# A change to a kernel

A Trainium2 kernel in raw Bass. Each change is traced through the code before it is run; then its result is given, and at the end why.

## The inputs

From the reference program:

~~~python
kernel_name = 'mk_gps_d2_gnn_r16_b4cb25'
~~~

The reference program's inputs, by name, type and shape:

~~~text
x: float32 [6250, 256]
src: int32 [106250]
dst: int32 [106250]
L0_gnn_W: float32 [256, 8, 32]
L0_gnn_att_src: float32 [8, 32]
L0_gnn_att_dst: float32 [8, 32]
L0_gnn_bias: float32 [256]
L0_mix_Wqkv: float32 [768, 256]
L0_mix_ln1_g: float32 [256]
L0_mix_ln1_b: float32 [256]
L0_mix_W1: float32 [256, 256]
L0_mix_b1: float32 [256]
L0_mix_W2: float32 [256, 256]
L0_mix_b2: float32 [256]
L0_mix_ln2_g: float32 [256]
L0_mix_ln2_b: float32 [256]
L0_ffn_router_w: float32 [8, 256]
L0_ffn_w1: float32 [8, 256, 256]
L0_ffn_b1: float32 [8, 256]
L0_ffn_w2: float32 [8, 256, 256]
L0_ffn_b2: float32 [8, 256]
L1_gnn_W1: float32 [4, 64, 256]
L1_gnn_a1: float32 [4, 128]
L1_gnn_W2: float32 [256, 256]
L1_gnn_a2: float32 [512]
L1_mix_W_qkv: float32 [256, 768]
L1_mix_b_qkv: float32 [768]
L1_mix_W_out: float32 [256, 256]
L1_mix_b_out: float32 [256]
L1_ffn_W1: float32 [256, 1024]
L1_ffn_b1: float32 [1024]
L1_ffn_Wg: float32 [1024, 8]
L1_ffn_bg: float32 [8]
L1_ffn_Wd: float32 [8, 1024, 256]
L1_ffn_bd: float32 [8, 256]
~~~

## The kernel

This version passes the check below. Parts that the changes do not touch are left out, as marked.

~~~python
from contextlib import ExitStack
import numpy as np
import concourse.bass as bass
from concourse import mybir
F32 = mybir.dt.float32
I32 = mybir.dt.int32
U32 = mybir.dt.uint32
BF16 = mybir.dt.bfloat16
ALU = mybir.AluOpType
ACT = mybir.ActivationFunctionType
AX = mybir.AxisListType
N = 6250
NB = 49
NP = NB * 128
LAST = N - 48 * 128
E = 106250
NT = 832
NS = NT + 48
NSP = 896
NW = 37
BIG = 1e30
ENGINES = ("sync", "scalar", "vector", "tensor", "gpsimd")
class Queues:
    def __init__(self, nc, ctx):
        self.nc, self.ctx = nc, ctx
        self.q = {e: [] for e in ENGINES}
        self.n_sems = 0
        self.sem = {}
        self.count = {}
        self.dmas = []
        self.phase("p")
    def new_sem(self, name):
        self.n_sems += 1
        return self.ctx.enter_context(self.nc.semaphore(f"{name}_{self.n_sems}"))
    def phase(self, name, engines=ENGINES):
        for e in engines:
            self.sem[e] = self.new_sem(f"{name}_{e}")
            self.count[e] = 0
    def op(self, eng, fns, *waits):
        if not isinstance(fns, (list, tuple)):
            fns = [fns]
        self.count[eng] += 1
        self.q[eng].append(([w for w in waits if w], fns, self.sem[eng], 1))
        return (self.sem[eng], self.count[eng])
    def free(self, eng, fn):
        self.q[eng].append(([], [fn], None, 0))
    def last(self, eng):
        return (self.sem[eng], self.count[eng]) if self.count[eng] else None
    def dma(self, eng, slot, fn, *waits):
        slot.n += 16
        self.q[eng].append(([w for w in waits if w], [fn], slot.sem, 16))
        return (slot.sem, slot.n)
    def barrier(self, name, *slots, pool=True):
        engines = ENGINES if pool else ENGINES[:-1]
        marks = [self.last(e) for e in engines] + [(s.sem, s.n) for s in slots if s.n]
        for e in engines:
            self.q[e].append(([m for m in marks if m], [], None, 0))
        self.phase(name, engines)
    def play(self, eng, e):
        seen = {}
        for waits, fns, sem, inc in self.q[eng]:
            for s, v in waits:
                if seen.get(id(s), 0) < v:
                    e.wait_ge(s, v)
                    seen[id(s)] = v
            for f in fns:
                r = f(e)
            if inc:
                r.then_inc(sem, inc)
class Slot:
    def __init__(self, Q, name):
        self.sem, self.n = Q.new_sem(name), 0
class Ring:
    def __init__(self, aps):
        self.aps, self.i = aps, 0
        self.freed = [() for _ in aps]
    def get(self):
        k = self.i % len(self.aps)
        self.i += 1
        assert self.freed[k] is not None, "a buffer is still in use"
        w, self.freed[k] = self.freed[k], None
        return k, self.aps[k], w
    def free(self, k, *tokens):
        self.freed[k] = tokens
def pipeline(gens):
    gens, live = list(gens), []
    while gens or live:
        if gens:
            live.append(gens.pop(0))
        for g in list(live):
            try:
                next(g)
            except StopIteration:
                live.remove(g)
class Arena:
    def __init__(self, t, size):
        self.t, self.size, self.at = t, size, 0
    def reset(self, at=0):
        self.at = at
    def take(self, *shape, dt=F32):
        n = int(np.prod(shape))
        words = n if dt in (F32, I32, U32) else (n + 1) // 2
        words += words % 2
        assert self.at + words <= self.size, (self.at, words, self.size)
        v = self.t[:, self.at:self.at + words]
        self.at += words
        if dt != F32:
            v = v.bitcast(dt)
        v = v[:, 0:n]
        if len(shape) == 2:
            v = v.rearrange("p (a b) -> p a b", b=shape[1])
        elif len(shape) == 3:
            v = v.rearrange("p (a b c) -> p a b c", b=shape[1], c=shape[2])
        return v
def program(nc, A, out, debug=None):
    ctx = ExitStack()
    with ctx:
        def sb(name, shape, dt=F32):
            return ctx.enter_context(nc.sbuf_tensor(name, shape, dt))
        Q = Queues(nc, ctx)
        op, dma = Q.op, Q.dma
        X = sb("X", [128, NB, 256])
        ART = sb("AR", [128, 33500])
        AR = Arena(ART, 33500)
        ident = sb("ident", [128, 128])
        iota_n = sb("iota_n", [128, 128])
        iota8 = sb("iota8", [128, 8])
# ... lines 128 to 130 left out
        REL = sb("REL", [128, NSP])
        SRCI = sb("SRCI", [128, NSP], I32)
        HI = sb("HI", [128, NSP])
        WORDS = sb("WORDS", [1, NW], I32)
        iota_p = sb("iota_p", [128, 1])
        ADS = sb("ADS", [128, NB * 8])
        ASS = sb("ASS", [128, NB])
        AD3 = sb("AD3", [128, NB * 32], BF16)
        AS3 = [sb(f"AS3_{i}", [128, NB], BF16) for i in range(3)]
        FAX = sb("FAX", [128, 392])
        rows4 = sb("rows4", [1, 4, 128])
        MV = sb("MV", [128, NB, 2])
        RS = sb("RS", [128, NB])
        BN = sb("BN", [128, 8, 6])
        banks = [ctx.enter_context(nc.psum_tensor(f"ps{i}", [128, 512], F32)) for i in range(8)]
        def scratch(name, shape, dt=F32):
            return nc.dram_tensor(name, shape, dt, kind="Internal").ap()
# ... lines 148 to 153 left out
        D_h = scratch("D_h", (NP, 256))
# ... lines 155 to 159 left out
        slots = [Slot(Q, f"d{i}") for i in range(12)]
        wslots = [Slot(Q, f"w{i}") for i in range(4)]
# ... lines 162 to 164 left out
        ARK = sb("ARK", [128, 256])
        O0 = sb("O0", [128, NB])
        gslots = [Slot(Q, f"g{i}") for i in range(12)]
        def copy_act(o, i):
            return lambda e: e.activation(o, i, ACT.Copy)
        def tt(o, a, b, f):
            return lambda e: e.tensor_tensor(o, a, b, f)
        def ts(o, a, s1, s2, f1, f2=None):
            if f2 is None:
                return lambda e: e.tensor_scalar(o, a, s1, None, f1)
            return lambda e: e.tensor_scalar(o, a, s1, s2, f1, f2)
        def stt(o, a, s, b, f1, f2):
            return lambda e: e.scalar_tensor_tensor(out=o, in0=a, scalar=s, in1=b, op0=f1, op1=f2)
        def rcp(o, i):
            return lambda e: e.reciprocal(o, i)
        def top8(o, i):
            return lambda e: e.max(o, i)
        def top8_at(o, v, i):
            return lambda e: e.max_index(o, v, i)
        def gelu(o, i, b):
            return lambda e: e.activation(o, i, ACT.Gelu, bias=b)
        def cp(o, i):
            return lambda e: e.tensor_copy(o, i)
        def mm(o, l, r, start=True, stop=True):
            return lambda e: e.matmul(o, l, r, start=start, stop=stop)
        def tr(o, i, k=128):
            return lambda e: e.transpose(o, i, ident[0:k, 0:k])
        def chain(*fns):
            t = None
            for f in fns:
                t = op("vector", f, Q.last("vector"))
            return t
        class Loader:
            def __init__(self):
                self.toks = []
            def load(self, o, i):
                s = slots[len(self.toks) % len(slots)]
                self.toks.append(dma("sync", s, lambda e: e.dma_start(o, i), (s.sem, s.n) if s.n else None))
                return self.toks[-1]
        L = Loader()
# ... lines 205 to 303 left out
        def stats():
            for b in range(NB):
                op("vector", (lambda b: lambda e: e.bn_stats(BN[:, b % 8, :], X[:, b, :]))(b), Q.last("vector"))
                op("vector", (lambda b: lambda e: e.bn_aggr(MV[:, b, :], BN[:, b % 8, :]))(b), Q.last("vector"))
        def rstd():
            a = op("scalar", lambda e: e.activation(RS[:, :], MV[:, :, 1], ACT.Sqrt, bias=eps[:, 0:1]), Q.last("vector"))
            return op("vector", lambda e: e.reciprocal(RS[:, :], RS[:, :]), a)
        def ring(n, *shape):
            return Ring([AR.take(*shape) for _ in range(n)])
        def xn_of(o, b):
            return ts(o, X[:, b, :], MV[:, b, 0:1], RS[:, b:b + 1], ALU.subtract, ALU.mult)
        def transposed(src_of, dstT, r_x, r_ps, *w):
            toks = [None] * NB
            def one(b):
                k, xt, fw = r_x.get()
                v = op("vector", src_of(b, xt), *fw, *w)
                yield
                kp, ps, fp = r_ps.get()
                pe = op("tensor", [tr(ps[:, 0:128], xt[:, 0:128]), tr(ps[:, 128:256], xt[:, 128:256])], v, *fp)
                r_x.free(k, pe)
                yield
                a = op("scalar", copy_act(dstT[:, :, 128 * b:128 * b + 128], ps[:, 0:256].rearrange("p (k t) -> p k t", k=2)), pe)
                r_ps.free(kp, a)
                toks[b] = a
            pipeline(one(b) for b in range(NB))
            return toks
        def att_columns(WA, base, W_view, a_src, a_dst, H, L):
            D = 256 // H
            tmp = AR.take(256)
            wb = AR.take(2, 256)
            t = [L.load(wb[:, 0, :], a_src.partition_broadcast(128)), L.load(wb[:, 1, :], a_dst.partition_broadcast(128))]
            r = None
            for k in range(2):
                for n in range(2):
                    op("vector", tt(tmp[:, :], W_view[:, k, 0:256], wb[:, n, :], ALU.mult), *L.toks, Q.last("vector"))
                    r = chain((lambda k, n: lambda e: e.tensor_reduce(WA[:, k, base + n * H:base + (n + 1) * H], tmp[:, :].rearrange("p (h d) -> p h d", h=H), AX.X, ALU.add))(k, n))
            return r
        def tables(XT, toks, WA, H, D_row, D_as, ADS, r_o, r_ps, wslots, *w):
            def one(b):
                kp, ps, fp = r_ps.get()
                pe = op("tensor", [mm(ps[:, 0:256 + 2 * H], XT[:, k, 128 * b:128 * b + 128], WA[:, k, 0:256 + 2 * H], k == 0, k == 1) for k in range(2)], toks[b], *w, *fp)
                yield
                ko, o, fo = r_o.get()
                a = op("scalar", [copy_act(o[:, 0:256 + H], ps[:, 0:256 + H]), copy_act(ADS[:, b * H:b * H + H], ps[:, 256 + H:256 + 2 * H])], pe, *fo)
                r_ps.free(kp, a)
                yield
                s = wslots[b % len(wslots)]
                rows = slice(128 * b, 128 * b + 128)
                t = [dma("sync", s, lambda e: e.dma_start(D_row[rows, :], o[:, 0:256]), a),
                     dma("sync", s, lambda e: e.dma_start(D_as[rows, :], o[:, 256:256 + H]), a)]
                r_o.free(ko, t[-1])
            pipeline(one(b) for b in range(NB))
        def ln_tile(src, dst, g, bb, sm, *w):
            op("vector", lambda e: e.bn_stats(sm[:, 0:6], src), *w, Q.last("vector"))
            v = chain(lambda e: e.bn_aggr(sm[:, 6:8], sm[:, 0:6]))
            yield v
            a = op("scalar", lambda e: e.activation(sm[:, 8:9], sm[:, 7:8], ACT.Sqrt, bias=eps[:, 0:1]), v)
            yield a
            op("vector", lambda e: e.reciprocal(sm[:, 9:10], sm[:, 8:9]), a)
            v = chain(ts(dst, src, sm[:, 6:7], sm[:, 9:10], ALU.subtract, ALU.mult),
                      tt(dst, dst, g, ALU.mult), tt(dst, dst, bb, ALU.add))
            yield v
# ... lines 366 to 386 left out
        EDGE = ART[:, 26332:33500]
        def split3(x, parts, tmp, *w):
            v = op("vector", cp(parts[0], x), *w)
            v = chain(tt(tmp, x, parts[0], ALU.subtract), cp(parts[1], tmp), tt(tmp, tmp, parts[1], ALU.subtract), cp(parts[2], tmp))
            return v
        def place(H, C, J, s):
            return EDGE[:, (s % J * C + s // J) * H:(s % J * C + s // J + 1) * H]
        def gather_scores(H, C, J, D_as):
            toks = []
            for n in range(NSP):
                s = n % C * J + n // C
                g = gslots[n % 12]
                t = dma("gpsimd", g, (lambda s: lambda e: e.indirect_dma_start(
                    out=place(H, C, J, s), out_offset=None, in_=D_as,
                    in_offset=bass.IndirectOffsetOnAxis(ap=SRCI[:, s:s + 1], axis=0)))(s), (g.sem, g.n) if g.n else None)
                toks.append(t)
            return toks
        def onehots(D_t, r_b, r_t, slot0, use, count=NSP // 8):
            def one(q):
                kb, rb, fb = r_b.get()
                sl = slots[slot0 + q % len(r_b.aps)]
                w = dma("sync", sl, lambda e: e.dma_start(rb, D_t[8 * q:8 * q + 8, :].rearrange("s e -> (s e)").partition_broadcast(128)), *fb, (sl.sem, sl.n))
                yield
                kt, st, ft = r_t.get()
                v = op("vector", ts(st, rb, iota_p[:, 0:1], None, ALU.is_equal), w, *ft)
                r_b.free(kb, v)
                yield
                for i in range(8):
                    pe = use(8 * q + i, st[:, 128 * i:128 * i + 128], v)
                r_t.free(kt, pe)
            pipeline(one(q) for q in range(count))
        BY_ROW = 432
        def gnn(H, C, J, slope, D_row, name, gathered):
            W = J * 128
            assert C * H == 128 and C * J == NSP
            YW = 256 + H
            TS = {8: 32, 4: 16, 1: 4}[H]
            AR.reset()
            SC = AR.take(7168)
            B2 = AR.take(7170)
            ADV = SC[:, 0:NSP * H] if H > 1 else SC[:, 1024:1024 + NSP]
            FA = AR.take(7168, dt=BF16)
            FB = AR.take(7168, dt=BF16)
            r_b = Ring([AR.take(1024, dt=BF16) for _ in range(5)])
            r_t = Ring([AR.take(1024, dt=BF16) for _ in range(4)])
            SC, B2w, FA, FB = SC[:, 0:W], B2[:, 0:W], FA[:, 0:W], FB[:, 0:W]
            B1 = EDGE[:, 0:W]
# ... lines 434 to 438 left out
            KW = B2[:, 0:W + 2]
# ... lines 440 to 450 left out
            ASV = None
            if H == 1:
                ASV = SC
# ... lines 454 to 456 left out
                def use(s, st, v):
                    if s % 8 == 0:
                        box["k"], box["ps"], box["w"] = r_p.get()
                    ps = box["ps"]
                    pe = op("tensor", [mm(ps[:, 49 * (s % 8):49 * (s % 8) + 49], st, AS3[n][:, :], n == 0, n == 2) for n in range(3)], v, *box["w"])
                    if s % 8 == 7:
                        op("vector", tt(mk[:, :].rearrange("p (s b) -> p s b", b=49), iota_n[:, 0:49].unsqueeze(1).to_broadcast([128, 8, 49]),
                                        HI[:, s - 7:s + 1].unsqueeze(2).to_broadcast([128, 8, 49]), ALU.is_equal), Q.last("vector"))
                        op("vector", tt(mk[:, :], mk[:, :], ps[:, 0:392], ALU.mult), pe, Q.last("vector"))
                        v = chain((lambda s: lambda e: e.tensor_reduce(ASV[:, s - 7:s + 1], mk[:, :].rearrange("p (s b) -> p s b", b=49), AX.X, ALU.add))(s))
                        r_p.free(box["k"], v)
                    return pe
# ... lines 469 to 477 left out
            PER = 112 // H
# ... lines 479 to 486 left out
                def f(e):
                    return e.matmul(ps[:, 3 * H * i:3 * H * i + 3 * H], st, AD3[:, bass.ds(box[0], 3 * H)] if s < NS else AD3[:, 48 * TS:48 * TS + 3 * H],
                                    start=True, stop=True)
# ... lines 490 to 514 left out
            def segscan(o, x, F, rev):
                d = (lambda ap: ap[:, ::-1]) if rev else (lambda ap: ap)
                end = 0 if rev else W - 1
                scan = lambda init: (lambda e: e.tensor_tensor_scan(d(o), d(F), d(x), init, ALU.add, ALU.max))
                v = chain(lambda e: e.tensor_reduce(sm[:, 1:2], F, AX.X, ALU.min))
                op("vector", scan(-BIG), v, Q.last("scalar"))
                v = chain(cp(sm[:, 0:1], o[:, end:end + 1]))
                pe = op("tensor", [tr(banks[7][0:1, 0:128], sm[:, 0:1]), tr(banks[7][0:1, 128:256], sm[:, 1:2])], v)
                r = lambda i: row[0:1, i, :]
                op("vector", [cp(r(0).rearrange("p (h c) -> p h c", h=H), banks[7][0:1, 0:128].rearrange("p (c h) -> p h c", h=H)),
# ... lines 525 to 527 left out
                ch = r(3).rearrange("p (c h) -> p h c", h=H)
                v = chain(lambda e: e.tensor_tensor_scan(d(r(2)), d(r(1)), d(r(0)), -BIG, ALU.add, ALU.max),
                          cp(ch[:, :, 0:C - 1], hc[:, :, 1:C]) if rev else cp(ch[:, :, 1:C], hc[:, :, 0:C - 1]))
                pe = op("tensor", mm(banks[7][:, 256:257], row[0:1, 3, :], ones[0:1, 0:1]), v)
                op("vector", cp(sm[:, 2:3], banks[7][:, 256:257]), pe)
                return chain(scan(sm[:, 2:3]))
            segscan(B1, SC, FA, False)
            segscan(B2w, B1, FB, True)
            v = chain(tt(SC, SC, B2w, ALU.subtract))
            a = op("scalar", lambda e: e.activation(SC, SC, ACT.Exp), v)
            for j0 in range(0, J, 4):
                nj = min(4, J - j0)
                kp, ps, fp = rp.get()
                pe = op("tensor", [tr(ps[:, 128 * i:128 * i + 128], SC[:, 128 * (j0 + i):128 * (j0 + i) + 128]) for i in range(nj)], a, *fp)
                a2 = op("scalar", copy_act(E1[:, 128 * j0:128 * (j0 + nj)], ps[:, 0:128 * nj]), pe)
                rp.free(kp, a2)
            Q.barrier(name + "b", *slots, *gslots)
            AR.reset()
            Yf = AR.take(NB * YW)
            G = ring(10, YW if H == 1 else 256)
            M = ring(4, YW)
            S = ring(4, 128)
            rp = Ring(banks[0:8])
            if H == 1:
                op("vector", [(lambda g: lambda e: e.memset(g[:, 256:257], 1.0))(g) for g in G.aps])
            filled = Q.last("vector")
            state = {"y": op("vector", lambda e: e.memset(Yf, 0.0))}
            def step(s):
                kg, gt, fg = G.get()
                sl = gslots[s % 10]
                gk = dma("gpsimd", sl, lambda e: e.indirect_dma_start(
                    out=gt[:, 0:256], out_offset=None, in_=D_row,
                    in_offset=bass.IndirectOffsetOnAxis(ap=SRCI[:, s:s + 1], axis=0)), *fg)
                for _ in range(6):
# ... lines 562 to 564 left out
                if H == 1:
                    w = v = op("vector", ts(st[:, :], iota_n[:, :], REL[:, s:s + 1], ee, ALU.is_equal, ALU.mult), *fS)
                    mt, w = gt, gk
                else:
                    kM, mt, fM = M.get()
                    op("vector", ts(st[:, :], iota_n[:, :], REL[:, s:s + 1], None, ALU.is_equal), *fS)
                    w = op("scalar", copy_act(mt[:, 256:YW], ee), *fM)
                    v = op("vector", tt(mt[:, 0:256].rearrange("p (h d) -> p h d", h=H), gt[:, :].rearrange("p (h d) -> p h d", h=H),
                                            ee.unsqueeze(2).to_broadcast([128, H, 256 // H]), ALU.mult), gk, *fM)
# ... lines 574 to 585 left out
                def add(e):
                    o = Yf[:, bass.ds(box[0], YW)]
                    return e.tensor_tensor(o, ps[:, 0:YW], o, ALU.add)
# ... lines 589 to 592 left out
            Y = Yf.rearrange("p (b n) -> p b n", b=NB)
# ... lines 594 to 602 left out
        XT = AR.take(2, NP)
        WA = AR.take(2, 272)
# ... lines 605 to 609 left out
        KVB = AR.take(2, 132)
        L = Loader()
# ... lines 612 to 620 left out
        rp = Ring(banks[0:4])
        toks = transposed(lambda b, o: xn_of(o, b), XT, ring(3, 256), rp, Q.last("vector"))
        tables(XT, toks, WA, 8, D_h, D_as8, ADS, ring(4, 272), rp, wslots, wa)
        Q.barrier("mix0a", *slots, *wslots)
        gathered = gather_scores(8, 16, 56, D_as8)
# ... lines 626 to 628 left out
        rp = Ring(banks[0:4])
        acc = []
        def kv_tile(b):
            K = 128 if b < 48 else LAST
# ... lines 633 to 650 left out
        pipeline(kv_tile(b) for b in range(NB))
# ... lines 652 to 656 left out
        groups = [(4 * g, 4) for g in range(12)] + [(48, 1)]
# ... lines 658 to 665 left out
        rp = Ring(banks[0:8])
        def mix0_group(b0, nb):
            w = 128 * nb
            kq, qt, fq = rq.get()
# ... lines 670 to 723 left out
            sms = []
            for i in range(nb):
                k1, x1 = x1s[i]
                kp, ps, fp = rp.get()
                pe = op("tensor", [mm(ps[:, 0:256], hT[:, k, 128 * i:128 * i + 128], W2[:, k, :], k == 0, k == 1) for k in range(2)], a2, *fp)
                op("vector", tt(x1[:, :], x1[:, :], bcs[:, 2, :], ALU.add), a)
                v = op("vector", tt(x1[:, :], x1[:, :], ps[:, 0:256], ALU.add), pe, Q.last("vector"))
                rp.free(kp, v)
                ks, sm, fs = rsm.get()
                gen = ln_tile(x1[:, :], x1[:, :], bcs[:, 3, :], bcs[:, 4, :], sm, v, *fs)
                next(gen)
                sms.append((ks, gen))
            rhT.free(kh, pe)
            for _, g in sms:
                next(g)
            for i, (ks, g) in enumerate(sms):
                k1, x1 = x1s[i]
                v = next(g)
                rsm.free(ks, v)
                v = chain(tt(X[:, b0 + i, :], X[:, b0 + i, :], x1[:, :], ALU.add))
                r1.free(k1, v)
        for b0, nb in groups:
            mix0_group(b0, nb)
        Q.barrier("gnn0", pool=False)
        Y = gnn(8, 16, 56, 0.2, D_h, "g0", gathered)
        AR.reset(NB * 264)
        bg = AR.take(256)
        L = Loader()
        t = L.load(bg[:, :], A["L0_gnn_bias"].partition_broadcast(128))
        for b in range(NB):
            op("vector", tt(Y[:, b, :], Y[:, b, :], bg[:, :], ALU.add), t)
            chain(stt(X[:, b, :], Y[:, b, :], 0.0, X[:, b, :], ALU.max, ALU.add))
        v = Q.last("vector")
        if debug is not None and debug == 0:
            return finish(nc, ctx, Q, X, out, slots)
        stats()
        Q.barrier("ffn0", *slots)
        rstd()
        AR.reset()
        RW = AR.take(2, 8)
        W1e, W2e = ring(3, 2, 256), ring(3, 2, 256)
        b1e = AR.take(8, 2)
        b2e = AR.take(256)
        XT = AR.take(2, NP)
        OUT = AR.take(4, 256)
        L = Loader()
        L.load(RW[:, :, :], A["routerT"].rearrange("(k p) n -> p k n", p=128))
        L.load(b1e[:, :, :], A["L0_ffn_b1"].rearrange("e (k p) -> p e k", p=128))
        L.load(b2e[0:8, :], A["L0_ffn_b2"])
        rx = ring(3, 256)
        rp = Ring(banks[0:8])
        toks = transposed(lambda b, o: xn_of(o, b), XT, rx, rp, Q.last("vector"))
        sm = ring(4, 64)
        COMB = AR.take(NB, 8)
        ct = AR.take(2, 128)
        rc = Ring([ct[:, 0, :], ct[:, 1, :]])
        rh = ring(2, 2, 512)
        def softmax8(ps, s_, pe, *w):
            v = op("vector", lambda e: e.tensor_reduce(s_[:, 8:9], ps, AX.X, ALU.max), pe, *w)
            v = chain(ts(s_[:, 9:10], s_[:, 8:9], -1.0, None, ALU.mult))
            a = op("scalar", lambda e: e.activation(s_[:, 0:8], ps, ACT.Exp, bias=s_[:, 9:10], accum_out=s_[:, 10:11]), v)
            op("vector", lambda e: e.reciprocal(s_[:, 11:12], s_[:, 10:11]), a)
            return chain(ts(s_[:, 0:8], s_[:, 0:8], s_[:, 11:12], None, ALU.mult)), a
        def route(b):
            kp, ps, fp = rp.get()
            pe = op("tensor", [mm(ps[:, 0:8], XT[:, k, 128 * b:128 * b + 128], RW[:, k, :], k == 0, k == 1) for k in range(2)], toks[b], *L.toks, *fp)
            yield
            k, s_, fs = sm.get()
            v, a = softmax8(ps[:, 0:8], s_, pe, *fs)
            rp.free(kp, a)
            yield
            iu = s_[:, 24:32].bitcast(U32)
            v = chain(top8(s_[:, 16:24], s_[:, 0:8]), top8_at(iu, s_[:, 16:24], s_[:, 0:8]),
                      cp(s_[:, 32:40], iu), tt(s_[:, 40:41], s_[:, 16:17], s_[:, 17:18], ALU.add),
                      ts(s_[:, 40:41], s_[:, 40:41], 1e-12, None, ALU.max),
                      lambda e: e.reciprocal(s_[:, 41:42], s_[:, 40:41]),
                      ts(s_[:, 42:44], s_[:, 16:18], s_[:, 41:42], None, ALU.mult),
                      ts(s_[:, 48:56], iota8[:, :], s_[:, 32:33], s_[:, 42:43], ALU.is_equal, ALU.mult),
                      ts(s_[:, 56:64], iota8[:, :], s_[:, 33:34], s_[:, 43:44], ALU.is_equal, ALU.mult),
                      tt(COMB[:, b, :], s_[:, 48:56], s_[:, 56:64], ALU.add))
            sm.free(k, v)
        pipeline(route(b) for b in range(NB))
        Q.barrier("ffn0b", *slots)
        rp = Ring(banks[0:8])
        def base(b):
            kp, ps, fp = rp.get()
            pe = op("tensor", tr(ps[0:8, 0:128], COMB[:, b, :]), *fp)
            yield
            kc, c_, fc = rc.get()
            a = op("scalar", copy_act(c_[0:8, :], ps[0:8, 0:128]), pe, *fc)
            rp.free(kp, a)
            kp, ps, fp = rp.get()
            pe = op("tensor", mm(ps[:, 0:256], c_[0:8, :], b2e[0:8, :]), a, *fp)
            rc.free(kc, pe)
            yield
            kx, x_, fx = rx.get()
            v = op("vector", xn_of(x_[:, :], b), *fx)
            op("vector", tt(x_[:, :], x_[:, :], ps[:, 0:256], ALU.add), pe, v)
            v = chain(tt(X[:, b, :], X[:, b, :], x_[:, :], ALU.add))
            rp.free(kp, v)
            rx.free(kx, v)
        pipeline(base(b) for b in range(NB))
        Q.barrier("ffn0c")
        rp = Ring(banks[0:8])
        for e_ in range(8):
            k1, w1, f1 = W1e.get()
            k2, w2, f2 = W2e.get()
            s1, s2 = wslots[e_ % 2], wslots[2 + e_ % 2]
            t1 = dma("sync", s1, (lambda e_, w1: lambda e: e.dma_start(w1[:, :, :], A["L0_ffn_w1"][e_].rearrange("(k p) n -> p k n", p=128)))(e_, w1), *f1, (s1.sem, s1.n))
            t2 = dma("sync", s2, (lambda e_, w2: lambda e: e.dma_start(w2[:, :, :], A["L0_ffn_w2"][e_].rearrange("(k p) n -> p k n", p=128)))(e_, w2), *f2, (s2.sem, s2.n))
            def group(b0, nb, e_=e_, w1=w1, w2=w2, t1=t1, t2=t2):
                w = 128 * nb
                kh, h, fh = rh.get()
                for m in range(2):
                    kp, ps, fp = rp.get()
                    pe = op("tensor", [mm(ps[:, 0:w], w1[:, k, 128 * m:128 * m + 128], XT[:, k, 128 * b0:128 * b0 + w], k == 0, k == 1) for k in range(2)], t1, *fp)
                    a = op("scalar", (lambda m, ps: lambda e: e.activation(h[:, m, 0:w], ps[:, 0:w], ACT.Gelu, bias=b1e[:, e_, m:m + 1]))(m, ps), pe, *fh)
                    rp.free(kp, a)
                yield
                for i in range(nb):
                    b = b0 + i
                    kp, ps, fp = rp.get()
                    pe = op("tensor", [mm(ps[:, 0:256], h[:, k, 128 * i:128 * i + 128], w2[:, k, :], k == 0, k == 1) for k in range(2)], a, t2, *fp)
                    v = op("vector", stt(X[:, b, :], ps[:, 0:256], COMB[:, b, e_:e_ + 1], X[:, b, :], ALU.mult, ALU.add), pe)
                    rp.free(kp, v)
                rh.free(kh, pe)
            pipeline(group(b0, nb) for b0, nb in groups)
            W1e.free(k1, Q.last("tensor"))
            W2e.free(k2, Q.last("tensor"))
        v = Q.last("vector")
        if debug is not None and debug == 1:
            return finish(nc, ctx, Q, X, out, slots)
        Q.op("vector", lambda e: e.memset(BN[:, 0, 0:1], 0.0), v)
        stats()
        Q.barrier("t1", *wslots)
        rstd()
        AR.reset()
        XT = AR.take(2, NP)
        WA = AR.take(2, 264)
# ... lines 863 to 866 left out
        L = Loader()
# ... lines 868 to 872 left out
        KV = AR.take(2, 256)
        mark = AR.at
        wa = att_columns(WA, 256, WA, A["ga_s1"], A["ga_d1"], 4, L)
        rp = Ring(banks[0:4])
        toks = transposed(lambda b, o: xn_of(o, b), XT, ring(3, 256), rp, Q.last("vector"))
        tables(XT, toks, WA, 4, D_z, D_as4, ADS, ring(4, 264), rp, wslots, wa)
        Q.barrier("mix1a", *slots, *wslots)
        gathered = gather_scores(4, 32, 28, D_as4)
        AR.reset(mark)
        rp = Ring(banks[0:4])
# ... lines 883 to 885 left out
        def centered_square(kv, sq, sm, v, b):
            v = op("vector", lambda e: e.tensor_reduce(sm[:, 0:1], kv[:, 0:256], AX.X, ALU.add), v)
            v = chain(ts(sm[:, 0:1], sm[:, 0:1], -1.0 / 256, None, ALU.mult))
            a = op("scalar", lambda e: e.activation(sq[:, 0:256], kv[:, 0:256], ACT.Square, bias=sm[:, 0:1], accum_out=sm[:, 1:2]), v)
            op("vector", ts(sm[:, 2:3], sm[:, 1:2], 1e-7, None, ALU.add), a)
            return chain(lambda e: e.reciprocal(sm[:, 3:4], sm[:, 2:3]), ts(sq[:, 0:256], sq[:, 0:256], sm[:, 3:4], None, ALU.mult))
        def kv1(b):
            K = 128 if b < 48 else LAST
# ... lines 894 to 910 left out
        pipeline(kv1(b) for b in range(NB))
# ... lines 912 to 919 left out
        rp = Ring(banks[0:8])
# ... lines 921 to 969 left out
        pipeline(out1(b) for b in range(NB))
        Q.barrier("gnn1", pool=False)
        Y = gnn(4, 32, 28, 0.01, D_z, "g1", gathered)
        AR.reset(NB * 260)
        WA = AR.take(2, 258)
        L = Loader()
        L.load(WA[:, :, 0:256], A["gW2T"].rearrange("(k p) n -> p k n", p=128))
        wa = att_columns(WA, 256, WA, A["ga_s2"], A["ga_d2"], 1, L)
        t1 = ring(3, 256)
        t2 = ring(3, 256)
        tT = ring(3, 2, 128)
        ro = ring(4, 258)
        rp = Ring(banks[0:8])
# ... lines 983 to 1010 left out
        pipeline(z2_tile(b) for b in range(NB))
        Q.barrier("gnn2", *slots, *wslots)
        Y = gnn(1, 128, 7, 0.01, D_z2, "g2", ())
# ... lines 1014 to 1018 left out
        stats()
        Q.barrier("ffn1")
        rstd()
        AR.reset()
        NE = NB + 7
        NG = NE // 4
# ... lines 1025 to 1030 left out
        L = Loader()
        L.load(W1[:, :, :], A["L1_ffn_W1"].rearrange("(k p) n -> p k n", p=128))
        L.load(Wg[:, :, :], A["L1_ffn_Wg"].rearrange("(m p) n -> p m n", p=128))
        L.load(b1[:, :], A["L1_ffn_b1"].rearrange("(m p) -> p m", p=128))
        L.load(bgc[0:8, 0:1], A["L1_ffn_bg"].unsqueeze(1))
        LD = [dma("sync", wslots[0], lambda e: e.dma_start(bd[0:1, :], A["L1_ffn_bd"].rearrange("e n -> (e n)").unsqueeze(0)), (wslots[0].sem, wslots[0].n))]
        wxt = dma("sync", wslots[1], lambda e: e.dma_start(D_xt[:, 0:256].rearrange("(b p) f -> p b f", p=128), X[:, :, :]), (wslots[1].sem, wslots[1].n))
        for e_ in range(8):
            LD.append(dma("sync", wslots[2 + e_ % 2], (lambda e_: lambda e: e.dma_start(Wd[:, :, 256 * e_:256 * e_ + 256], A["L1_ffn_Wd"][e_].rearrange("(m p) n -> p m n", p=128)))(e_),
                          (wslots[2 + e_ % 2].sem, wslots[2 + e_ % 2].n)))
        mark = AR.at
        rxt = ring(2, 2, 512)
        rH = ring(1, 8, 512)
        rx = ring(3, 256)
        rl = ring(2, 512)
        rs = ring(3, 4, 32)
        aux = AR.take(NB, 4)
        rp = Ring(banks[0:8])
        op("vector", [cp(aux[:, :, 0], MV[:, :, 0]), cp(aux[:, :, 1], RS[:, :])], Q.last("vector"))
        def route1(b0, nb):
            w = 128 * nb
            kX, xt, fX = rxt.get()
            for i in range(nb):
                k, x_, fx = rx.get()
                v = op("vector", xn_of(x_[:, :], b0 + i), *fx)
                kp, ps, fp = rp.get()
                pe = op("tensor", [tr(ps[:, 0:128], x_[:, 0:128]), tr(ps[:, 128:256], x_[:, 128:256])], v, *fp)
                rx.free(k, pe)
                a = op("scalar", copy_act(xt[:, :, 128 * i:128 * i + 128], ps[:, 0:256].rearrange("p (k t) -> p k t", k=2)), pe, *fX)
                rp.free(kp, a)
            yield
            kH, h, fH = rH.get()
            for m in range(8):
                kp, ps, fp = rp.get()
                pe = op("tensor", [mm(ps[:, 0:w], W1[:, k, 128 * m:128 * m + 128], xt[:, k, 0:w], k == 0, k == 1) for k in range(2)], a, *L.toks, *fp)
                a2 = op("scalar", gelu(h[:, m, 0:w], ps[:, 0:w], b1[:, m:m + 1]), pe, *fH)
                rp.free(kp, a2)
            rxt.free(kX, pe)
            kp, ps, fp = rp.get()
            pe = op("tensor", [mm(ps[0:8, 0:w], Wg[:, m, :], h[:, m, 0:w], m == 0, m == 7) for m in range(8)], a2, *fp)
# ... lines 1071 to 1094 left out
        pipeline(route1(b0, nb) for b0, nb in groups)
# ... lines 1096 to 1099 left out
        O, PF, BS = AR.take(NB, 8), AR.take(NB, 8), AR.take(8, NB)
        CUM, TE = AR.take(8 * NB), AR.take(8, NB)
# ... lines 1102 to 1111 left out
        IDG = AR.take(NE, dt=I32)
        assert AR.at <= 33500
        wpw = dma("sync", slots[0], lambda e: e.dma_start(pw1[0:1, :], A["pow2"][0:72].unsqueeze(0)), (slots[0].sem, slots[0].n))
        IT = dict(allow_small_or_imprecise_dtypes=True)
# ... lines 1116 to 1119 left out
        EI = aux[:, :, 3]
# ... lines 1121 to 1140 left out
        END = CUM[:, :].rearrange("p (e b) -> p e b", b=NB)[:, 0:7, NB - 1]
# ... lines 1142 to 1173 left out
        XA = Arena(X[:, :, :].rearrange("p b f -> p (b f)"), NB * 256)
        rG = Ring([XA.take(260) for _ in range(12)])
        rO = Ring([XA.take(256) for _ in range(8)])
        rx = Ring([XA.take(256) for _ in range(4)])
        rc = Ring([XA.take(2) for _ in range(12)])
        rH = Ring([AR.take(8, 512), XA.take(8, 512)])
        rxt = ring(2, 2, 512)
        orow1 = AR.take(128)
        vo = op("vector", lambda e: e.memset(orow1[:, :], 1.0))
        rp = Ring(banks[0:8])
# ... lines 1184 to 1218 left out
                def bias_mm(e, ps=ps, box=box):
                    return e.matmul(ps[:, 0:256], orow1[0:1, :], bd[0:1, bass.ds(box[0], 256)], start=True, stop=False)
                def e_mm(m, i=i, ps=ps, box=box):
                    return lambda e: e.matmul(ps[:, 0:256], h[:, m, 128 * i:128 * i + 128], Wd[:, m, bass.ds(box[0], 256)], start=False, stop=(m == 7))
# ... lines 1223 to 1237 left out
        pipeline(ffn1(q) for q in range(NG))
        Q.barrier("end", *oslot8)
        finish(nc, ctx, Q, X, out, None)
def finish(nc, ctx, Q, X, out, slots):
    s = slots[0] if slots else None
    v = Q.last("vector")
    if s:
      Q.dma("sync", s, lambda e: e.dma_start(out[0:6144, :].rearrange("(b p) f -> p b f", p=128), X[:, 0:48, :]), v, (s.sem, s.n))
    if s:
      t = Q.dma("sync", slots[1], lambda e: e.dma_start(out[6144:N, :], X[0:LAST, 48, :]), v, (slots[1].sem, slots[1].n))
      Q.q["sync"].append(([t, (s.sem, s.n)], [], None, 0))
    ctx.enter_context(nc.allow_non_contiguous_dma(reason="short columns of tables"))
    block = ctx.enter_context(nc.Block())
    @block.sync
    def _(e):
        Q.play("sync", e)
    @block.scalar
    def _(e):
        Q.play("scalar", e)
    @block.vector
    def _(e):
        Q.play("vector", e)
    @block.tensor
    def _(e):
        Q.play("tensor", e)
    @block.gpsimd
    def _(e):
        Q.play("gpsimd", e)
def kernel(debug=None, **inputs):
# ... lines 1267 to 1271 left out
    w1 = x["L1_gnn_W1"]
# ... lines 1273 to 1290 left out
    for k, v in arrays.items():
        v = _np.ascontiguousarray(v)
        fed[f"in_{k}"] = v
        args[k] = nc.dram_tensor(f"in_{k}", v.shape, _mybir.dt.from_np(v.dtype), kind="ExternalInput").ap()
    out = nc.dram_tensor("out_0", (N, 256), _mybir.dt.float32, kind="ExternalOutput").ap()
# ... lines 1296 to 1299 left out
~~~

## The check

Each version is built for the chip and then run in the instruction-level simulator with its race detector on. The run must end, and the outputs must be finite and agree with the reference within bounds. A version can fail by a data race, a semaphore race, a deadlock, NaN or inf, wrong values, a read of memory that it has not written, or a refusal by the build. The simulator fills memory that was never written with NaN and refuses most reads of bytes that still belong to an earlier tile. The race detector takes semaphore waits and drains, with what follows from them, as order. Queue order serves between TensorE's matmuls and transposes, except in the row-tile case below; on another engine it does not order a compute instruction's write after an earlier compute instruction's read, whatever the distance. It also counts as data races, when nothing orders them, two engines on one PSUM bank and 32-partition quadrant, reads included; two matmuls from different row tiles of one tiling mode into one bank and quadrant; and two Pool instructions in which different Q7 cores both read or both write the same 16 partitions, the cores being counted from each operand's start partition. A wait on an engine's compute instruction covers its earlier compute instructions. Most reads of SBUF or PSUM bytes last written under another tensor's name are refused, padding included.

## Change 1, to the kernel above

~~~diff
--- before.py
+++ after.py
@@ -415,8 +415,8 @@
                     pe = use(8 * q + i, st[:, 128 * i:128 * i + 128], v)
                 r_t.free(kt, pe)
             pipeline(one(q) for q in range(count))
-        BY_ROW = 432
-        def gnn(H, C, J, slope, D_row, name, gathered):
+        BY_ROW = 544
+        def gnn(H, C, J, slope, D_row, name, gathered, ahead=None):
             W = J * 128
             assert C * H == 128 and C * J == NSP
             YW = 256 + H
@@ -542,6 +542,8 @@
                 a2 = op("scalar", copy_act(E1[:, 128 * j0:128 * (j0 + nj)], ps[:, 0:128 * nj]), pe)
                 rp.free(kp, a2)
             Q.barrier(name + "b", *slots, *gslots)
+            if ahead:
+                ahead()
             AR.reset()
             Yf = AR.take(NB * YW)
             G = ring(10, YW if H == 1 else 256)
@@ -745,7 +747,15 @@
         for b0, nb in groups:
             mix0_group(b0, nb)
         Q.barrier("gnn0", pool=False)
-        Y = gnn(8, 16, 56, 0.2, D_h, "g0", gathered)
+        WH = ART[:, 17500:25692].rearrange("p (w e k n) -> p w e k n", w=2, e=8, k=2)
+        EW = []
+        def ahead0():
+            for i, n in enumerate(("L0_ffn_w1", "L0_ffn_w2")):
+                for q in range(2):
+                    sl = wslots[2 * i + q]
+                    EW.append(dma("sync", sl, (lambda i, q, n: lambda e: e.dma_start(
+                        WH[:, i, 4 * q:4 * q + 4], A[n][4 * q:4 * q + 4].rearrange("e (k p) n -> p e k n", p=128)))(i, q, n), (sl.sem, sl.n)))
+        Y = gnn(8, 16, 56, 0.2, D_h, "g0", gathered, ahead0)
         AR.reset(NB * 264)
         bg = AR.take(256)
         L = Loader()
@@ -761,95 +771,122 @@
         rstd()
         AR.reset()
         RW = AR.take(2, 8)
-        W1e, W2e = ring(3, 2, 256), ring(3, 2, 256)
         b1e = AR.take(8, 2)
         b2e = AR.take(256)
-        XT = AR.take(2, NP)
-        OUT = AR.take(4, 256)
+        COMB = AR.take(NB, 8)
+        rx = ring(4, 256)
+        rxt = ring(2, 2, 512)
+        rh = ring(2, 2, 512)
+        sm = ring(2, 4, 64)
+        rc = ring(2, 512)
+        assert AR.at <= 17500
         L = Loader()
         L.load(RW[:, :, :], A["routerT"].rearrange("(k p) n -> p k n", p=128))
         L.load(b1e[:, :, :], A["L0_ffn_b1"].rearrange("e (k p) -> p e k", p=128))
         L.load(b2e[0:8, :], A["L0_ffn_b2"])
-        rx = ring(3, 256)
-        rp = Ring(banks[0:8])
-        toks = transposed(lambda b, o: xn_of(o, b), XT, rx, rp, Q.last("vector"))
-        sm = ring(4, 64)
-        COMB = AR.take(NB, 8)
-        ct = AR.take(2, 128)
-        rc = Ring([ct[:, 0, :], ct[:, 1, :]])
-        rh = ring(2, 2, 512)
-        def softmax8(ps, s_, pe, *w):
-            v = op("vector", lambda e: e.tensor_reduce(s_[:, 8:9], ps, AX.X, ALU.max), pe, *w)
-            v = chain(ts(s_[:, 9:10], s_[:, 8:9], -1.0, None, ALU.mult))
-            a = op("scalar", lambda e: e.activation(s_[:, 0:8], ps, ACT.Exp, bias=s_[:, 9:10], accum_out=s_[:, 10:11]), v)
-            op("vector", lambda e: e.reciprocal(s_[:, 11:12], s_[:, 10:11]), a)
-            return chain(ts(s_[:, 0:8], s_[:, 0:8], s_[:, 11:12], None, ALU.mult)), a
-        def route(b):
-            kp, ps, fp = rp.get()
-            pe = op("tensor", [mm(ps[:, 0:8], XT[:, k, 128 * b:128 * b + 128], RW[:, k, :], k == 0, k == 1) for k in range(2)], toks[b], *L.toks, *fp)
-            yield
-            k, s_, fs = sm.get()
-            v, a = softmax8(ps[:, 0:8], s_, pe, *fs)
-            rp.free(kp, a)
-            yield
-            iu = s_[:, 24:32].bitcast(U32)
-            v = chain(top8(s_[:, 16:24], s_[:, 0:8]), top8_at(iu, s_[:, 16:24], s_[:, 0:8]),
-                      cp(s_[:, 32:40], iu), tt(s_[:, 40:41], s_[:, 16:17], s_[:, 17:18], ALU.add),
-                      ts(s_[:, 40:41], s_[:, 40:41], 1e-12, None, ALU.max),
-                      lambda e: e.reciprocal(s_[:, 41:42], s_[:, 40:41]),
-                      ts(s_[:, 42:44], s_[:, 16:18], s_[:, 41:42], None, ALU.mult),
-                      ts(s_[:, 48:56], iota8[:, :], s_[:, 32:33], s_[:, 42:43], ALU.is_equal, ALU.mult),
-                      ts(s_[:, 56:64], iota8[:, :], s_[:, 33:34], s_[:, 43:44], ALU.is_equal, ALU.mult),
-                      tt(COMB[:, b, :], s_[:, 48:56], s_[:, 56:64], ALU.add))
-            sm.free(k, v)
-        pipeline(route(b) for b in range(NB))
-        Q.barrier("ffn0b", *slots)
-        rp = Ring(banks[0:8])
-        def base(b):
-            kp, ps, fp = rp.get()
-            pe = op("tensor", tr(ps[0:8, 0:128], COMB[:, b, :]), *fp)
-            yield
+        rf = Ring(banks[0:2])
+        rp = Ring(banks[2:8])
+        front_of, x_of = {}, {}
+        def front(b0, nb):
+            kX, xt, fX = rxt.get()
+            pairs = [range(i, min(i + 2, nb)) for i in range(0, nb, 2)]
+            ts_ = []
+            for pr in pairs:
+                kp, ps, fp = rf.get()
+                for i in pr:
+                    b = b0 + i
+                    k, x_, fx = rx.get()
+                    v = op("vector", xn_of(x_[:, :], b), *fx)
+                    pe = op("tensor", [tr(ps[:, 256 * (i % 2) + 128 * j:256 * (i % 2) + 128 * j + 128], x_[:, 128 * j:128 * j + 128]) for j in range(2)], v, *fp)
+                    v = op("vector", tt(X[:, b, :], X[:, b, :], x_[:, :], ALU.add), v)
+                    rx.free(k, v, pe)
+                    x_of[b] = v
+                ts_.append((kp, ps, pe))
+            front_of[b0] = (kX, xt, None)
+            yield
+            for pr, (kp, ps, pe) in zip(pairs, ts_):
+                n = len(pr)
+                c = slice(128 * pr[0], 128 * pr[0] + 128 * n)
+                v = op("scalar", copy_act(xt[:, :, c].rearrange("p k (i t) -> p i k t", t=128), ps[:, 0:256 * n].rearrange("p (i k t) -> p i k t", k=2, t=128)), pe, *fX)
+                rf.free(kp, v)
+            front_of[b0] = (kX, xt, v)
+            yield
+            kp, ps, fp = rf.get()
+            pe = op("tensor", [mm(ps[:, 8 * i:8 * i + 8], xt[:, k, 128 * i:128 * i + 128], RW[:, k, :], k == 0, k == 1)
+                               for i in range(nb) for k in range(2)], v, *L.toks, *fp)
+            yield
+            ks, s_, fs = sm.get()
+            lt = s_[:, 0, 0:8 * nb].rearrange("p (t e) -> p t e", e=8)
+            top = s_[:, 1, 0:8 * nb].rearrange("p (t e) -> p t e", e=8)
+            iu = s_[:, 2, :].bitcast(U32)[:, 0:8 * nb].rearrange("p (t e) -> p t e", e=8)
+            fi = s_[:, 3, 0:8 * nb].rearrange("p (t e) -> p t e", e=8)
+            q = lambda n: s_[:, 3, 32 + 4 * n:32 + 4 * n + nb]
+            bc = lambda a: a.unsqueeze(2).to_broadcast([128, nb, 8])
+            i8 = iota8[:, :].unsqueeze(1).to_broadcast([128, nb, 8])
+            op("vector", cp(lt, ps[:, 0:8 * nb].rearrange("p (t e) -> p t e", e=8)), pe, *fs)
+            v = chain(lambda e: e.tensor_reduce(q(0), lt, AX.X, ALU.max), tt(lt, lt, bc(q(0)), ALU.subtract))
+            rf.free(kp, v)
+            a = op("scalar", lambda e: e.activation(lt, lt, ACT.Exp), v)
+            yield
+            op("vector", lambda e: e.tensor_reduce(q(1), lt, AX.X, ALU.add), a)
+            v = chain(rcp(q(2), q(1)), tt(lt, lt, bc(q(2)), ALU.mult))
+            v = op("vector", [top8(top[:, i, :], lt[:, i, :]) for i in range(nb)], v)
+            v = op("vector", [top8_at(iu[:, i, :], top[:, i, :], lt[:, i, :]) for i in range(nb)], v)
+            C = COMB[:, b0:b0 + nb, :]
+            v = chain(cp(fi, iu), tt(q(3), top[:, :, 0], top[:, :, 1], ALU.add), ts(q(3), q(3), 1e-12, None, ALU.max), rcp(q(4), q(3)),
+                      tt(top[:, :, 0], top[:, :, 0], q(4), ALU.mult), tt(top[:, :, 1], top[:, :, 1], q(4), ALU.mult),
+                      tt(C, i8, bc(fi[:, :, 0]), ALU.is_equal), tt(C, C, bc(top[:, :, 0]), ALU.mult),
+                      tt(lt, i8, bc(fi[:, :, 1]), ALU.is_equal), tt(lt, lt, bc(top[:, :, 1]), ALU.mult), tt(C, C, lt, ALU.add))
+            sm.free(ks, v)
+            yield
+            kp, ps, fp = rf.get()
+            pe = op("tensor", [tr(ps[0:8, 128 * i:128 * i + 128], COMB[:, b0 + i, :]) for i in range(nb)], v, *fp)
             kc, c_, fc = rc.get()
-            a = op("scalar", copy_act(c_[0:8, :], ps[0:8, 0:128]), pe, *fc)
-            rp.free(kp, a)
-            kp, ps, fp = rp.get()
-            pe = op("tensor", mm(ps[:, 0:256], c_[0:8, :], b2e[0:8, :]), a, *fp)
+            a = op("scalar", copy_act(c_[0:8, 0:128 * nb], ps[0:8, 0:128 * nb]), pe, *fc)
+            rf.free(kp, a)
+            yield
+            ts_ = []
+            for pr in pairs:
+                kp, ps, fp = rf.get()
+                pe = op("tensor", [mm(ps[:, 256 * (i % 2):256 * (i % 2) + 256], c_[0:8, 128 * i:128 * i + 128], b2e[0:8, :]) for i in pr], a, *fp)
+                ts_.append((kp, ps, pe))
             rc.free(kc, pe)
             yield
-            kx, x_, fx = rx.get()
-            v = op("vector", xn_of(x_[:, :], b), *fx)
-            op("vector", tt(x_[:, :], x_[:, :], ps[:, 0:256], ALU.add), pe, v)
-            v = chain(tt(X[:, b, :], X[:, b, :], x_[:, :], ALU.add))
-            rp.free(kp, v)
-            rx.free(kx, v)
-        pipeline(base(b) for b in range(NB))
-        Q.barrier("ffn0c")
-        rp = Ring(banks[0:8])
-        for e_ in range(8):
-            k1, w1, f1 = W1e.get()
-            k2, w2, f2 = W2e.get()
-            s1, s2 = wslots[e_ % 2], wslots[2 + e_ % 2]
-            t1 = dma("sync", s1, (lambda e_, w1: lambda e: e.dma_start(w1[:, :, :], A["L0_ffn_w1"][e_].rearrange("(k p) n -> p k n", p=128)))(e_, w1), *f1, (s1.sem, s1.n))
-            t2 = dma("sync", s2, (lambda e_, w2: lambda e: e.dma_start(w2[:, :, :], A["L0_ffn_w2"][e_].rearrange("(k p) n -> p k n", p=128)))(e_, w2), *f2, (s2.sem, s2.n))
-            def group(b0, nb, e_=e_, w1=w1, w2=w2, t1=t1, t2=t2):
-                w = 128 * nb
-                kh, h, fh = rh.get()
-                for m in range(2):
-                    kp, ps, fp = rp.get()
-                    pe = op("tensor", [mm(ps[:, 0:w], w1[:, k, 128 * m:128 * m + 128], XT[:, k, 128 * b0:128 * b0 + w], k == 0, k == 1) for k in range(2)], t1, *fp)
-                    a = op("scalar", (lambda m, ps: lambda e: e.activation(h[:, m, 0:w], ps[:, 0:w], ACT.Gelu, bias=b1e[:, e_, m:m + 1]))(m, ps), pe, *fh)
-                    rp.free(kp, a)
-                yield
-                for i in range(nb):
-                    b = b0 + i
-                    kp, ps, fp = rp.get()
-                    pe = op("tensor", [mm(ps[:, 0:256], h[:, k, 128 * i:128 * i + 128], w2[:, k, :], k == 0, k == 1) for k in range(2)], a, t2, *fp)
-                    v = op("vector", stt(X[:, b, :], ps[:, 0:256], COMB[:, b, e_:e_ + 1], X[:, b, :], ALU.mult, ALU.add), pe)
-                    rp.free(kp, v)
-                rh.free(kh, pe)
-            pipeline(group(b0, nb) for b0, nb in groups)
-            W1e.free(k1, Q.last("tensor"))
-            W2e.free(k2, Q.last("tensor"))
+            for pr, (kp, ps, pe) in zip(pairs, ts_):
+                b, n = b0 + pr[0], len(pr)
+                v1 = op("vector", tt(X[:, b:b + n, :], X[:, b:b + n, :], ps[:, 0:256 * n].rearrange("p (i f) -> p i f", f=256), ALU.add), pe, *[x_of[b + i] for i in range(n)])
+                rf.free(kp, v1)
+                for i in range(n):
+                    x_of[b + i] = v1
+        def expert(b0, nb, e_):
+            w = 128 * nb
+            kX, xt, vx = front_of[b0]
+            kh, h, fh = rh.get()
+            for m in range(2):
+                kp, ps, fp = rp.get()
+                pe = op("tensor", [mm(ps[:, 0:w], WH[:, 0, e_, k, 128 * m:128 * m + 128], xt[:, k, 0:w], k == 0, k == 1) for k in range(2)], *EW, vx, *fp)
+                a = op("scalar", gelu(h[:, m, 0:w], ps[:, 0:w], b1e[:, e_, m:m + 1]), pe, *fh)
+                rp.free(kp, a)
+            if e_ == 7:
+                rxt.free(kX, pe)
+            yield
+            yield
+            for i in range(nb):
+                b = b0 + i
+                kp, ps, fp = rp.get()
+                pe = op("tensor", [mm(ps[:, 0:256], h[:, k, 128 * i:128 * i + 128], WH[:, 1, e_, k, :], k == 0, k == 1) for k in range(2)], a, *fp)
+                v = op("vector", stt(X[:, b, :], ps[:, 0:256], COMB[:, b, e_:e_ + 1], X[:, b, :], ALU.mult, ALU.add), pe, x_of[b])
+                x_of[b] = v
+                rp.free(kp, v)
+            rh.free(kh, pe)
+        pipeline([front(*groups[0])])
+        order = []
+        for g, (b0, nb) in enumerate(groups):
+            for e_ in range(8):
+                if e_ == 0 and g + 1 < len(groups):
+                    order.append(front(*groups[g + 1]))
+                order.append(expert(b0, nb, e_))
+        pipeline(order)
         v = Q.last("vector")
         if debug is not None and debug == 1:
             return finish(nc, ctx, Q, X, out, slots)
@@ -1040,7 +1077,7 @@
                           (wslots[2 + e_ % 2].sem, wslots[2 + e_ % 2].n)))
         mark = AR.at
         rxt = ring(2, 2, 512)
-        rH = ring(1, 8, 512)
+        rH = ring(2, 8, 512)
         rx = ring(3, 256)
         rl = ring(2, 512)
         rs = ring(3, 4, 32)
~~~

### Trace

1. The diff in order.
 - `BY_ROW` goes from 432 to 544, and `gnn` gains `ahead`.
 - `ahead()` runs after barrier `name + "b"`.
 - `WH` is ART words 17500 to 25692. `ahead0` issues four sync DMAs into it on `wslots[0..3]` and keeps the tokens in `EW`.
 - Layer 0's FFN is rewritten. `XT`, `W1e`/`W2e`, `transposed`, `softmax8`, `route`, `base` and barriers ffn0b and ffn0c go. `front`/`expert` arrive, with `rf` on banks 0-1, `rp` on banks 2-7, and rings `rx` 4, `rxt` 2, `rh` 2, `sm` 2, `rc` 2.
 - In the last FFN's routing, `rH` goes from one buffer to two.

2. `BY_ROW`: its readers are not printed, so nothing is concluded from it.

3. Does `WH` overwrite live bytes? Before the barrier, the printed takes in `gnn` are SC 0-7168, B2 to 14338, FA to 17922, FB to 21506, `r_b` to 24066 and `r_t` to 26114. `WH` covers parts of FA, FB, `r_b` and `r_t`. `Q.barrier(name + "b", *slots, *gslots)` makes sync wait for every engine and those slots before the DMAs. After the reset, Yf ends at 12936, G at 15496, M at 16552 and S at 17064, all below 17500. EDGE starts at 26332. The lines that place E1 are left out; the printed takes after the reset are clear of `WH`.

4. The DMAs themselves: 2·8·2·256 = 8192 words, which fills `WH`. Each destination `WH[:, i, 4q:4q+4]` is [128,4,2,256], and the source view `"e (k p) n -> p e k n"` has the same shape with 256 contiguous elements last. Each call waits `(sl.sem, sl.n)`, evaluated before `slot.n += 16`, so each semaphore has one DMA in flight. Expert matmuls wait `*EW`. No fault here.

5. Space in the rewritten FFN: RW 16, b1e 16, b2e 256, COMB 392, rx 1024, rxt 2048, rh 2048, sm 512, rc 1024, in all 7336 words. This meets `assert AR.at <= 17500`.

6. Can a `Ring.get` hit its assert? `front` has eight segments and `expert` three. `front(*groups[0])` runs alone. In `order`, F1 starts at round 0 and ends at round 7; E(0,e) starts at round 1+e; F2 starts at round 9.
 - `rxt`: F0 has buffer 0 and F1 buffer 1. F2 needs buffer 0 at round 9, and E(0,7) freed it at round 8.
 - `rh`: E(0,2) at round 3 needs the buffer of E(0,0), whose third segment runs earlier in that round. E(1,0) at round 10 needs the buffer of E(0,6), freed at round 9.
 - `rf`: two gets in the first segment, both freed in the second, then one, one and two. Successive fronts never overlap.
 - The last group has nb = 1 and needs fewer. The ring asserts hold.

7. PSUM banks: `rf` and `rp` are disjoint. Each reader waits `pe`, and each later tensor write waits the reader through `*fp`. In the router bank, groups i run one after another with `k == 0` starting each; the Trainium skill says a first matmul clears bits and not data, so finished columns survive.

8. Which waits left with the removed block? The old call was `transposed(..., rx, rp, Q.last("vector"))`. That token was the reciprocal issued by `rstd()`, and `transposed` passed it as `*w` to every `src_of` op. The new line is `v = op("vector", xn_of(x_[:, :], b), *fx)`. What orders the read of `RS`?

9. Vector queue after barrier ffn0: `rstd` queues `e.reciprocal(RS[:, :], RS[:, :])`, waiting on the scalar Sqrt `a`. Its returned token is discarded. Takes, loads (on sync) and ring building put nothing on vector. The next vector entry is the first `xn_of` in `front(0, 4)`, which is `ts(x_, X[:, 0, :], MV[:, 0, 0:1], RS[:, 0:1], ...)`. For the first trip `rx.get()` returns `()`, so `*fx` is empty. `play` therefore emits no `wait_ge` between the two instructions. MV was written before the barrier, but RS is written after it.

10. Does queue order cover it? The Trainium skill states that the VectorE drain does not make a same-engine read-after-write safe, and that a statistic used as the next op's per-partition scalar operand was measured stale in every trial without a semaphore. That is this pair: writer and reader are adjacent and RS is the scalar operand. The check takes semaphore waits and drains as order, and neither is present. The following op, the X addition, waits `v` of this xn and thereby covers the reciprocal, so block 0 is the exposed trip; blocks 1 to 48 are covered. The pair is unordered on every schedule.

11. Does the other use of the idiom differ? `route1` also gives xn only `*fx`, but there a vector copy of MV and RS with wait `Q.last("vector")` stands in front. No such line exists here.

12. `b1e` is read by the gelu, which waits only `pe`. The tensor queue has already waited `*L.toks` at group 0's router matmul, and a wait on an engine's compute instruction covers its earlier compute instructions and the waits before them, so scalar is ordered after the load. `b2e` is covered by the same queue.

13. X chain: the xn read, then the X addition waiting `v`, then the bias addition waiting `x_of`, then each `stt` waiting `x_of[b]`. COMB's last write precedes these through the `chain` waits. Small tiles `lt`, `top`, `fi` and `C` are chained op by op; the lists of `top8` and `top8_at` calls write disjoint rows and the last is awaited.

14. Operands: `copy_act` over `p i k t` has three free dims, and the two sides agree at n = 2 and n = 1. `top8` reads eight values. q(4) is columns 48 to 48+nb of 64. VectorE ops with a PSUM input take only one. These read as legal.

15. The larger `rH`: rxt 2048, rH 8192, rx 768, rl 1024, rs 384 and aux 196 come to 12612 words (50448 bytes). The takes before `mark` are left out. From their views, W1 is 2048, Wg 64, b1 8, bgc 2, Wd 16384 and bd 2048, or 20554 words, giving 33166 of 33500 (132664 of 134000 bytes). It fits if nothing else is taken there; the exact total cannot be formed.

16. Weighing: the ordering gap on `RS` is certain on every schedule. The space total and `BY_ROW` rest on unseen lines and show no printed fault. The forecast is that the build succeeds and the race detector reports the reciprocal's write of `RS` against the first `xn_of` read.

Verdict before the run: it fails with a data race (chance of passing: 7 in 100).

### Result

The version failed with a data race.

~~~text
RaceCondition: Single-core race (core 0)
READ(RS) without proper synchronization with prior op WRITE(RS) which is DVE instruction #4571, but this READ is only synchronized with DVE instructions through #4570.
Prior Instruction I-27475 : DVE Reciprocal wait:S[ffn0_scalar_71]>=1 out=[dt.float32@RS_set:[[49, 128], [1, 49]]] in=[dt.float32@RS_set:[[49, 128], [1, 49]]]  update:S[ffn0_vector_72]++1
Current Instruction I-27476 : DVE TensorScalarPtr out=[dt.float32@AR_set+680:[[33500, 128], [1, 256]]] in=[dt.float32@X_set:[[12544, 128], [1, 256]], dt.float32@MV_set:[[98, 128], [1, 1]], dt.float32@RS_set:[[49, 128], [1, 1]]] op0=AluOpType.subtract reverse0=False op1=AluOpType.mult reverse1=False apply_transpose=False is_tensor_scalar_addr=False is_scalar_tensor_tensor=False is_tensor_tensor_scan=False negate_second_output=False  update:S[ffn0_vector_72]++1
~~~

## Trying a fix

Steps 8 to 10 found this fault. I-27475, DVE instruction #4571, is the `e.reciprocal(RS[:, :], RS[:, :])` of `rstd()`; I-27476 is block 0's `xn_of`, whose `*fx` is empty. The read is ordered only through #4570. A repair must hand `front` the reciprocal's token.

~~~diff
--- before.py
+++ after.py
@@ -788,4 +788,5 @@
         rp = Ring(banks[2:8])
         front_of, x_of = {}, {}
+        rs_done = Q.last("vector")
         def front(b0, nb):
             kX, xt, fX = rxt.get()
@@ -797,5 +798,5 @@
                     b = b0 + i
                     k, x_, fx = rx.get()
-                    v = op("vector", xn_of(x_[:, :], b), *fx)
+                    v = op("vector", xn_of(x_[:, :], b), *fx, rs_done)
                     pe = op("tensor", [tr(ps[:, 256 * (i % 2) + 128 * j:256 * (i % 2) + 128 * j + 128], x_[:, 128 * j:128 * j + 128]) for j in range(2)], v, *fp)
                     v = op("vector", tt(X[:, b, :], X[:, b, :], x_[:, :], ALU.add), v)
~~~

No vector entry lies between `rstd()` and the new line, so `rs_done` is the reciprocal's token, and `play` emits its wait before block 0's `xn_of`; later blocks find it already seen. No space or count changes. `route1` keeps its awaited copy of RS. The race stopped the run, so a later fault may still be hidden: the second `rH` buffer moves `aux`, and left-out lines read `BY_ROW` and place later tiles. The printed chains of X, COMB and the banks hold, which favours a pass. Chance of passing: 83 in 100.

The patched version passed the check.

The run confirms that the missing wait was the fault and that no later one reaches the check; the patched version was not run on a chip. `rs_done` cures the fault by ordering the read after the reciprocal, and gives up no part of the change. "A repair must hand `front` the reciprocal's token" is too strong: a copy of `RS` that itself waits on the reciprocal, as before `route1`, would also order it. The other printed `xn_of` callers need no mending.

## Why change 1 failed

The check's statement counts waits and drains as order, so a vector instruction that reads what the one before it on the queue wrote needs one. In the passing kernel, `transposed(..., rx, rp, Q.last("vector"))` supplied it to every `xn_of` that `transposed` issued.

On a chip harm is to be expected (not run), for the reason from the Trainium skill in step 10. A stale value would be the square root in place of its reciprocal.

The trace in hindsight. The forecast before the first run was right. Steps 8 to 10 decided it. Two side remarks are inexact, without effect on the forecast: in step 12 the gelu waits `*fh` as well as `pe`, and in step 13 no wait inside `chain` covers the last write of COMB, which is ordered by the transposes' wait on `v` and the bias addition's wait on the later matmuls. The recounts hold: 7336 words for the FFN, round 9 for the third `front`, 12612 and 33166 words in step 15. Step 2 left `BY_ROW` open, step 3 the place of E1, and step 15 the exact space total, each because lines are left out. The patched version passes the check, so none of the three is a second fault that the check sees.

To carry over. When a helper call is replaced by new code, list the tokens passed into it and find each one's successor: here the vector engine's own reciprocal needed a wait before the next vector instruction read its result as a scalar.
